# A change to a kernel

A Trainium2 kernel in raw Bass. Each change is traced through the code before it is run; then its result is given, and at the end why.

## The inputs

From the reference program:

~~~python
kernel_name = 'mk_gnn_ffn_d4_gnn_r8_9f68f3'
~~~

The reference program's inputs, by name, type and shape:

~~~text
x: float32 [2500, 256]
src: int32 [80000]
dst: int32 [80000]
L0_gnn_W_l: float32 [256, 256]
L0_gnn_W_r: float32 [256, 256]
L0_gnn_b_r: float32 [256]
L0_ffn_Wr: float32 [256, 8]
L0_ffn_br: float32 [8]
L0_ffn_W1: float32 [8, 256, 512]
L0_ffn_b1: float32 [8, 512]
L0_ffn_W2: float32 [8, 512, 256]
L0_ffn_b2: float32 [8, 256]
L0_ffn_gamma: float32 [256]
L0_ffn_beta: float32 [256]
L1_gnn_W: float32 [256, 256]
L1_gnn_b: float32 [256]
L1_gnn_gamma: float32 [256]
L1_gnn_beta: float32 [256]
L1_ffn_router_w1: float32 [256, 128]
L1_ffn_router_b1: float32 [128]
L1_ffn_router_w2: float32 [128, 6]
L1_ffn_router_b2: float32 [6]
L1_ffn_expert_w1: float32 [6, 256, 256]
L1_ffn_expert_b1: float32 [6, 256]
L1_ffn_expert_w2: float32 [6, 256, 256]
L1_ffn_expert_b2: float32 [6, 256]
L1_ffn_expert_w3: float32 [6, 256, 256]
L1_ffn_expert_b3: float32 [6, 256]
L2_gnn_W1: float32 [256, 1024]
L2_gnn_b1: float32 [1024]
L2_gnn_W2: float32 [1024, 256]
L2_gnn_b2: float32 [256]
L2_ffn_gamma: float32 [256]
L2_ffn_beta: float32 [256]
L2_ffn_Wr: float32 [256, 8]
L2_ffn_br: float32 [8]
L2_ffn_W1: float32 [8, 256, 512]
L2_ffn_b1: float32 [8, 512]
L2_ffn_W2: float32 [8, 512, 256]
L2_ffn_b2: float32 [8, 256]
L3_gnn_W: float32 [256, 64]
L3_gnn_Wl: float32 [4, 64]
L3_gnn_Wr: float32 [4, 64]
L3_gnn_b: float32 [64]
L3_ffn_Wr: float32 [256, 8]
L3_ffn_br: float32 [8]
L3_ffn_W1: float32 [8, 256, 256]
L3_ffn_b1: float32 [8, 256]
L3_ffn_g1: float32 [8, 256]
L3_ffn_be1: float32 [8, 256]
L3_ffn_m1: float32 [8, 256]
L3_ffn_v1: float32 [8, 256]
L3_ffn_W2: float32 [8, 256, 256]
L3_ffn_b2: float32 [8, 256]
L3_ffn_g2: float32 [8, 256]
L3_ffn_be2: float32 [8, 256]
L3_ffn_m2: float32 [8, 256]
L3_ffn_v2: float32 [8, 256]
L3_ffn_Wo: float32 [8, 256, 256]
L3_ffn_bo: float32 [8, 256]
~~~

## The kernel

This version passes the check below. Parts that the changes do not touch are left out, as marked.

~~~python
from contextlib import ExitStack
import concourse.bass as bass
from concourse import mybir
F32 = mybir.dt.float32
F32R = mybir.dt.float32r
F16 = mybir.dt.float16
I32 = mybir.dt.int32
ALU = mybir.AluOpType
ACT = mybir.ActivationFunctionType
AX = mybir.AxisListType
P = 128
N = 2500
D = 256
DK = D // P
NT = -(-N // P)
NP = NT * P
BLK = 512
NB = NP // BLK
TB = BLK // P
# ... lines 20 to 38 left out
Y_SCALE = 2048.0
AGG_SCALE = 2.0 / Y_SCALE
# ... lines 41 to 45 left out
DA = DO + 1
PW = 4 * DA
class Steps:
    def __init__(self, eng, sem, base=0):
        self.eng, self.sem, self.n = eng, sem, base
# ... lines 51 to 62 left out
def phase_setup(nc, m, x, src, dst):
    sem = nc.alloc_semaphore
# ... lines 65 to 69 left out
    with (
# ... lines 71 to 83 left out
        nc.psum_tensor("turn_ps", [P, 8, 4, P], F32) as ps,
# ... lines 85 to 209 left out
def prepare(nc, m, mats, all_stored, ahead):
    sem = nc.alloc_semaphore
# ... lines 212 to 221 left out
    with (
# ... lines 223 to 235 left out
        nc.sbuf_tensor("spare_low", [P, 2, NP], F16) as low,
        nc.psum_tensor("deg_ps", [P, 2, BLK], F32) as ps,
        nc.psum_tensor("deg_top_ps", [P, BLK], F32) as top_ps,
        nc.psum_tensor("spare_ps", [P, BLK], F32) as sps,
        nc.psum_tensor("turned_ps", [P, 4, BLK], F32) as tps,
        nc.Block() as block,
    ):
# ... lines 243 to 366 left out
        def _(act):
            def x_out(n):
                b, k = divmod(n, DK)
                act.wait_ge(x_turned, n + 1)
                act.activation(m.xT[:, k, b * BLK:(b + 1) * BLK], tps[:, n % 4, :], ACT.Copy).then_inc(x_copied, 1)
# ... lines 372 to 376 left out
            for i, (_w, out_sb) in enumerate(mats):
                act.wait_ge(w_turned, i + 1)
                act.activation(out_sb[:, :, :], tps[:, 2 * (i % 2):2 * (i % 2) + 2, 0:D], ACT.Copy).then_inc(w_copied, 1)
            for b in range(NB):
                act.wait_ge(spread, b + 1)
                act.activation(m.dinv_row[:, b * BLK:(b + 1) * BLK], ps[:, b % 2, :], ACT.Copy).then_inc(copied, 1)
def phase_counts(nc, m, mats):
    sem = nc.alloc_semaphore
# ... lines 385 to 390 left out
    with (
        nc.sbuf_tensor("x_st", [P, NT, 6], F32) as x_st,
        nc.sbuf_tensor("x_stat", [P, 3, NT], F32) as x_stat,
        nc.sbuf_tensor("turn_high", [P, 2, NT, P], F16) as high,
        nc.sbuf_tensor("turn_low", [P, 2, NT, P], F16) as low,
        nc.sbuf_tensor("count_row", [P, 2, 2, NP], F16) as row,
    ):
        with (
            nc.sbuf_tensor("hot_lo", [P, UN, SR * KW], F16) as hot_lo,
            nc.sbuf_tensor("hot_key", [P, UN, SR * KW], F16) as hot_key,
            nc.psum_tensor("count_ps", [P, 4, BLK], F32) as acc,
            nc.psum_tensor("cturn_ps", [P, 2, 2, BLK], F32) as tps,
            nc.Block() as block,
        ):
# ... lines 405 to 415 left out
            def _(dve):
# ... lines 417 to 441 left out
                mean, var, tmp = (x_stat[:, i, :] for i in range(3))
# ... lines 443 to 452 left out
            def _(pe):
# ... lines 454 to 456 left out
                def sums(t, q, i):
                    pe.wait_ge(low_out, t * QS + (q + 1))
                    pe.matmul(acc[:, q % 4, 0:KW], m.zeros16[:, :], m.numbers[:, 0:KW], start=True, stop=False,
                              skip_group_check=True)
# ... lines 461 to 468 left out
                def rest(t, u, q):
                    pe.wait_ge(high_out, t * QS + (q + 1))
                    pe.matmul(acc[:, q % 4, 0:KW].rearrange("p (s d) -> p s d", d=WD), m.less2_16[:, :],
                              high[:, u, :, q * WD:(q + 1) * WD], start=False, stop=True,
                              skip_group_check=True).then_inc(rest_mm, 1)
# ... lines 474 to 481 left out
                def tile(t, u, i, before):
                    for q in range(QS):
# ... lines 484 to 488 left out
                        else:
                            pe.matmul(acc[:, q % 4, 0:2], m.zeros16[:, :], m.numbers[:, 0:2], start=False, stop=False,
                                      skip_group_check=True).then_inc(rest_mm, 1)
# ... lines 492 to 504 left out
            def _(act):
                act.sem_inc(low_out, 4)
                act.sem_inc(row_out, 2)
                def copy_high(t, u, q):
                    act.wait_ge(rest_mm, t * QS + (q + 1))
                    act.activation(high[:, u, :, q * WD:(q + 1) * WD], acc[:, q % 4, 0:KW].rearrange("p (s d) -> p s d", d=WD),
                                   ACT.Copy, scale=0.5).then_inc(high_out, 1)
                def copy_low(t, u, q):
                    act.wait_ge(rest_mm, t * QS + (q + 2))
                    act.activation(low[:, u, :, q * WD:(q + 1) * WD], acc[:, q % 4, 0:KW].rearrange("p (s d) -> p s d", d=WD),
                                   ACT.Copy, scale=0.5).then_inc(low_out, 1)
                def copy_row(t, u, b, stored):
# ... lines 517 to 520 left out
                    act.activation(row[:, u, :, cut], tps[:, (u + b) % 2, :, :], ACT.Copy,
                                   accum_out=m.deg_part[:, ds(t, 1), b]).then_inc(row_out, 1)
                def tile(t, u, before, stored, rows_stored):
                    if stored is not None:
# ... lines 525 to 575 left out
def phase_norm(nc, m, name, src, out, outT=None, gamma=None, beta=None, scale=None, finish=None, kept=None, twice=False,
               ahead=None):
    sem = nc.alloc_semaphore
# ... lines 579 to 582 left out
    by_act = range(NB) if gamma is not None else range(NB - 2, NB) if outT is None else ()
    ahead_in = sem(f"{name}_ahead_in")
    with (
        nc.sbuf_tensor(f"{name}_st", [P, NT, 6], F32) as st,
        nc.sbuf_tensor(f"{name}_mean", [P, NT], F32) as mean,
        nc.sbuf_tensor(f"{name}_var", [P, NT], F32) as var,
        nc.sbuf_tensor(f"{name}_tmp", [P, NT], F32) as tmp,
        nc.sbuf_tensor(f"{name}_off", [P, NT], F32) as off,
        nc.sbuf_tensor(f"{name}_gb", [P, 2, D], F32) as gb,
        nc.psum_tensor(f"{name}_ps", [P, 4, TB, P], F32) as ps,
        nc.Block() as block,
    ):
        def part(a, b):
            return a[:, b * TB:(b + 1) * TB, :]
        @block.sync
        def _(sp):
            if gamma is not None:
                sp.dma_start(gb[:, 0, :], gamma.partition_broadcast(P)).then_inc(affine_in, 16)
            if beta is not None:
                sp.dma_start(gb[:, 1, :], beta.partition_broadcast(P)).then_inc(affine_in, 16)
            if ahead is not None:
# ... lines 604 to 606 left out
            if kept is not None:
                for b in range(NB):
                    sp.wait_ge(ready, (b + 1) * TB)
                    sp.dma_start(kept[b * BLK:(b + 1) * BLK, :].rearrange("(t p) d -> p t d", p=P),
                                 part(out, b)).then_inc(stored, 16)
                sp.wait_ge(stored, 16 * NB)
        @block.vector
        def _(dve):
# ... lines 615 to 619 left out
            stats_steps(own, dve, st, mean[:, :], var[:, :], tmp[:, :], twice)
# ... lines 621 to 623 left out
            if scale is not None:
                own.join(dve.tensor_tensor(tmp[:, :], tmp[:, :], scale[:, :], ALU.mult))
            if by_act:
                dve.scalar_tensor_tensor(off[:, :], mean[:, :], -1.0, tmp[:, :], ALU.mult, ALU.mult).then_inc(rooted, 1)
            for b in range(NB):
                for t in range(b * TB, (b + 1) * TB):
                    if b not in by_act:
                        dve.tensor_scalar(out[:, t, :], src[:, t, :], mean[:, t:t + 1], tmp[:, t:t + 1],
                                          ALU.subtract, ALU.mult).then_inc(ready, 1)
            if gamma is not None:
                dve.wait_ge(affine_in, 16 if beta is None else 32)
                ga, be = (gb[:, i:i + 1, :].to_broadcast([P, TB, D]) for i in range(2))
                for b in range(NB):
                    v, xv = part(out, b), part(m.x, b)
# ... lines 638 to 648 left out
        def _(act):
# ... lines 650 to 653 left out
            for b in by_act:
                for t in range(b * TB, (b + 1) * TB):
                    act.activation(out[:, t, :], src[:, t, :], ACT.Identity, bias=off[:, t:t + 1],
                                   scale=tmp[:, t:t + 1]).then_inc(normed, 1)
            if outT is not None:
                for b in range(NB):
                    for k in range(DK):
                        n = b * DK + k
                        act.wait_ge(turned, n + 1)
                        act.activation(outT[:, k, b * BLK:(b + 1) * BLK],
                                       ps[:, n % 4, :, :].rearrange("p q n -> p (q n)"), ACT.Copy).then_inc(turned_out, 1)
        @block.tensor
        def _(pe):
            if outT is not None:
                for b in range(NB):
                    pe.wait_ge(ready, (b + 1) * TB)
                    for k in range(DK):
                        n = b * DK + k
                        if n >= 4:
                            pe.wait_ge(turned_out, n - 3)
                        for q in range(TB):
                            mm = pe.transpose(ps[:, n % 4, q, :], out[:, b * TB + q, k * P:(k + 1) * P], m.ident[:, :])
                        mm.then_inc(turned, 1)
def phase_gather(nc, m, name, y, kind, first, row=None, w=None, w_self=None, bias=None, gamma=None, beta=None, kept=None, ahead=None, bn=None):
    sem = nc.alloc_semaphore
    at_in = [sem(f"{name}_at_in{i}") for i in range(2)]
    agg_mm, agg_out, lin_mm, lin_out, bias_in, selfed, y_high, y_low, low_in, low_used = (
        sem(f"{name}_{s}") for s in ("agg_mm", "agg_out", "lin_mm", "lin_out", "bias_in", "selfed", "y_high", "y_low",
# ... lines 682 to 697 stand in the diff
        nc.psum_tensor(f"{name}_lin2", [P, TB, D], F32) as lin2,
        nc.psum_tensor(f"{name}_nps", [P, DK, BLK], F32) as nps,
        nc.Block() as block,
    ):
        normed = kind != "keep"
        ROOTS = 2 if kind == "loop" else 1
        ahead_in = sem(f"{name}_ahead_in")
# ... lines 705 to 710 stand in the diff
                                         "affine_in", "stored"))
        x_out = m.xn if kind == "loop" else m.o
        def part(a, b):
            return a[:, b * TB:(b + 1) * TB, :]
        @block.sync
        def _(sp):
            def load_low(b):
# ... lines 718 to 723 stand in the diff
                sp.dma_start(bias_sb[:, :], bias.partition_broadcast(P)).then_inc(bias_in, 16)
            if gamma is not None:
                sp.dma_start(gb[:, 1, :], beta.partition_broadcast(P)).then_inc(affine_in, 16)
                sp.dma_start(gb[:, 0, :], gamma.partition_broadcast(P)).then_inc(affine_in, 16)
            def keep_rows(b):
                sp.wait_ge(ready, (b + 1) * TB)
                sp.dma_start(kept[b * BLK:(b + 1) * BLK, :].rearrange("(t p) d -> p t d", p=P),
                             part(x_out, b)).then_inc(stored, 16)
            if row is not None:
                sp.dma_start(bias_sb[:, :], row.partition_broadcast(P)).then_inc(bias_in, 16)
            for b in range(NB):
# ... lines 735 to 742 left out
                if bn is not None and b == BN_AT:
                    for i, vectors in enumerate(bn[0]):
                        for j, v in enumerate(vectors):
                            sp.dma_start(v_rows[:, i, j, :], v.rearrange("e (f p) -> (e f) p", p=P)).then_inc(bn_in, 16)
                if kept is not None and b >= 2:
                    keep_rows(b - 2)
            if bn is not None:
                sp.wait_ge(bn_dve, 3)
                for i, tile in enumerate(bn[1]):
                    sp.dma_start(tile, v_sb[:, i, 0:2, :]).then_inc(bn_kept, 16)
                sp.wait_ge(bn_kept, 32)
            if ahead is not None:
                sp.wait_ge(y_low, NB)
                for tile, src in ahead():
                    sp.dma_start(tile, src).then_inc(ahead_in, 16)
                sp.wait_ge(ahead_in, 16 * len(ahead()))
            if kept is not None:
                keep_rows(NB - 2)
                keep_rows(NB - 1)
# ... lines 762 to 767 stand in the diff
                pe.wait_ge(ready, (b + 1) * TB)
                pe.wait_ge(turned_out, b * DK)
                for k in range(DK):
                    for q in range(TB):
                        mm = pe.transpose(nps[:, k, q * P:(q + 1) * P], x_out[:, b * TB + q, k * P:(k + 1) * P], m.ident[:, :])
                    mm.then_inc(turned, 1)
            for b in range(NB):
# ... lines 775 to 780 stand in the diff
                        for j in range(5):
                            pe.transpose(lin[:, 2 * i, j * 16:(j + 1) * 16], v_rows[:, i, j, :],
                                         m.ident[0:16, 0:16]).then_inc(bn_turned, 1)
                last = [(NT - 1, 1)]
                for s in range(NT):
                    if normed and b and s == TURN_AT:
                        turn(b - 1)
                    if b == 0 and s % TB == 0:
                        pe.wait_ge(y_low, s // TB + 1)
                    for k in range(DK):
                        for part in range(2):
                            if (s, part) not in last:
                                pe.matmul(ps[:, k, :], y2[:, part, s, k * P:(k + 1) * P], columns(b, s),
                                          start=(s == 0 and part == 0), stop=False, skip_group_check=True)
                if kind == "loop":
                    for k in range(DK):
                        for q in range(TB):
                            for part in range(2):
                                pe.matmul(ps[:, k, q * P:(q + 1) * P], y2[:, part, b * TB + q, k * P:(k + 1) * P],
                                          m.half16[:, :], start=False, stop=False, skip_group_check=True)
                with pe.If(pe.value_load(m.has_low[0:1, 0:1], min_val=0, max_val=1) > 0):
                    pe.wait_ge(low_in, 16 * (b + 1))
                    for k in range(DK):
                        for s in range(NT):
                            for part in range(2):
                                mm = pe.matmul(ps[:, k, :], y2[:, part, s, k * P:(k + 1) * P], at_low[:, :, s, :],
                                               start=False, stop=False, skip_group_check=True)
                    mm.then_inc(low_used, 1)
                for k in range(DK):
                    for s, part in last:
                        mm = pe.matmul(ps[:, k, :], y2[:, part, s, k * P:(k + 1) * P], columns(b, s),
                                       start=False, stop=True, skip_group_check=True)
                mm.then_inc(agg_mm, 1)
# ... lines 814 to 831 stand in the diff
        def _(pool):
            if row is not None:
                pool.wait_ge(bias_in, 16)
                for b in range(NB):
                    xv = part(m.x, b)
                    pool.tensor_tensor(xv, xv, bias_sb[:, :].unsqueeze(1).to_broadcast([P, TB, D]), ALU.add)
        @block.scalar
        def _(act):
            def take_root(b, i):
# ... lines 841 to 843 left out
            def norm_part(b):
                take_root(b, 0)
                if kind == "loop":
                    act.wait_ge(off_made, b + 1)
                    for t in range(b * TB, (b + 1) * TB):
                        act.activation(m.o[:, t, :], m.o[:, t, :], ACT.Identity, bias=off[:, t:t + 1],
                                       scale=stat[:, 0, 2, t:t + 1]).then_inc(scaled, 1)
                    take_root(b, 1)
                for k in range(DK):
                    act.wait_ge(turned, b * DK + k + 1)
                    act.activation(m.xT[:, k, b * BLK:(b + 1) * BLK], nps[:, k, :], ACT.Copy).then_inc(turned_out, 1)
# ... lines 855 to 860 stand in the diff
                    act.activation(v_sb[:, i, 4, :], v_sb[:, i, 4, :], ACT.Sqrt).then_inc(bn_root, 1)
            if kind == "keep":
                return
# ... lines 864 to 874 stand in the diff
            for c in range(NB):
# ... lines 876 to 881 stand in the diff
            def stats(b, i, src):
                cut = slice(b * TB, (b + 1) * TB)
                for t in range(b * TB, (b + 1) * TB):
                    own.step(dve.bn_stats(st[:, i, t, :], src[:, t, :]))
                dve.wait_ge(own.sem, own.n)
                mean, var, tmp = (stat[:, i, j, cut] for j in range(3))
                stats_steps(own, dve, st[:, i, cut, :], mean, var, tmp, False)
                dve.sem_inc(want_root, 1)
                dve.wait_ge(root, b * ROOTS + i + 1)
                own.join(dve.reciprocal(tmp, var))
                return mean, tmp
            def scale_x(b, i):
                for t in range(b * TB, (b + 1) * TB):
                    dve.tensor_scalar(x_out[:, t, :], m.x[:, t, :], stat[:, i, 0, t:t + 1], stat[:, i, 2, t:t + 1],
                                      ALU.subtract, ALU.mult).then_inc(ready, 1)
            def add_to_x(b):
                v, xv = part(m.o, b), part(m.x, b)
                mean, tmp = stats(b, 0, m.o)
                dve.scalar_tensor_tensor(off[:, b * TB:(b + 1) * TB], mean, -1.0, tmp, ALU.mult, ALU.mult).then_inc(off_made, 1)
                dve.wait_ge(affine_in, 32)
                dve.wait_ge(scaled, (b + 1) * TB)
                ga, be = (gb[:, i:i + 1, :].to_broadcast([P, TB, D]) for i in range(2))
# ... lines 904 to 906 left out
            for b in range(NB):
                if kind == "keep":
                    dve.wait_ge(agg_mm, b + 1)
                    cut = slice(b * BLK, (b + 1) * BLK)
                    dve.scalar_tensor_tensor(m.xT[:, :, cut], ps[:, :, :], AGG_SCALE,
                                             m.dinv_row[:, cut].unsqueeze(1).to_broadcast([P, DK, BLK]), ALU.mult,
                                             ALU.mult).then_inc(agg_out, 1)
                    if bn is not None and b == BN_AT:
                        dve.wait_ge(bn_turned, 10)
                        for i in range(2):
                            own.join(dve.tensor_copy(v_sb[:, i, :, :].rearrange("p j r -> p (j r)"), lin[:, 2 * i, 0:80]))
                        dve.sem_inc(bn_dve, 1)
                        for i in range(2):
                            own.join(dve.tensor_scalar(v_sb[:, i, 4, :], v_sb[:, i, 4, :], 1e-3, None, ALU.add))
                        dve.sem_inc(bn_dve, 1)
                        dve.wait_ge(bn_root, 2)
                        for i in range(2):
                            b_, g_, be_, mu_, sd = (v_sb[:, i, j, :] for j in range(5))
                            own.join(dve.reciprocal(sd, sd))
                            own.join(dve.tensor_tensor(g_, g_, sd, ALU.mult))
                            own.join(dve.tensor_tensor(b_, b_, mu_, ALU.subtract))
                            own.join(dve.tensor_tensor(b_, b_, g_, ALU.mult))
# ... lines 929 to 934 stand in the diff
                    if kind == "mean":
                        own.join(dve.scalar_tensor_tensor(m.x[:, t, :], lin[:, q, :], m.inv_count[:, t:t + 1],
                                                          m.x[:, t, :], ALU.mult, ALU.add))
                        own.join(dve.tensor_tensor(m.x[:, t, :], lin2[:, q, :], m.x[:, t, :], ALU.add))
                        ins = dve.tensor_tensor(m.x[:, t, :], m.x[:, t, :], bias_sb[:, :], ALU.add)
                    else:
                        ins = dve.scalar_tensor_tensor(m.o[:, t, :], lin[:, q, :], m.dinv_loop[:, t:t + 1],
                                                       bias_sb[:, :], ALU.mult, ALU.add)
                ins.then_inc(lin_out, 1)
                dve.wait_ge(lin_out, b + 1)
                if kind == "loop":
# ... lines 946 to 948 left out
def softmax_steps(own, dve, exp, lg, top, tmp, T, EX):
# ... lines 950 to 952 left out
    own.join(dve.tensor_tensor(lg, lg, wide(top), ALU.subtract))
# ... lines 954 to 969 left out
def top2_weights(own, dve, exp, s):
    own.join(dve.tensor_tensor(s.d, s.m2, s.m1, ALU.subtract))
# ... lines 972 to 990 left out
def phase_routed(nc, m, name, kind, EX, wr, br, widths, mats, biases, bout, func, RB, held, wr1=None, br1=None):
    sem = nc.alloc_semaphore
# ... lines 993 to 995 left out
    NL = NH + 1
# ... lines 997 to 1013 left out
    r.w_in = [[sem(f"{name}_w{i}_in{u}") for u in range(2)] for i in range(NL)]
    KR = 1 if kind == "mlp" else DK
    r.pair_y = nc.dram_tensor(f"{name}_pair_y", (PAIRS + NPT * P, D), F32, kind="Internal").ap()
# ... lines 1017 to 1021 left out
    with ExitStack() as ctx:
        sb = lambda n, shape, dt=F32: ctx.enter_context(nc.sbuf_tensor(f"{name}_{n}", shape, dt))
# ... lines 1024 to 1028 left out
        with ExitStack() as wctx:
            wb = lambda n, shape, dt=F32: wctx.enter_context(nc.sbuf_tensor(f"{name}_{n}", shape, dt))
            r.w_stage = [wb(f"w{i}_in", [P, 2, KT[i], outs[i]]) for i in range(NL)]
            r.w_parts = [[wb(f"w{i}_{s}", [P, EX if held and i == NH else 2, KT[i], outs[i]], F32R)
                          for s in ("high", "low")] for i in range(NL)]
            with ExitStack() as rctx:
# ... lines 1035 to 1037 left out
                w1_sb = rb("w_hid", [P, DK, P]) if kind == "mlp" else None
                b1_sb = rb("b_hid", [P, 1]) if kind == "mlp" else None
                hid = rb("hid", [P, NP]) if kind == "mlp" else None
# ... lines 1041 to 1047 left out
                chosen = rb("chosen", [P, NT + 1, EX], F16)
                before, ones16 = rb("before", [P, P], F16), rb("ones16", [P, P], F16)
# ... lines 1050 to 1054 left out
                lo_no, hi_no, tile_no = rb("lo_no", [P, P], F16), rb("hi_no", [P, NPT], F16), rb("tile_no", [P, 2 * NT], F16)
# ... lines 1056 to 1060 left out
                at_lo, at_hi = rb("at_lo", [P, 2, NT], F16), rb("at_hi", [P, 2, NT], F16)
                lows = rb("lows", [P, 2 * NT, P], F16)
                highs = rb("highs", [P, 2 * NT, 2, NPT], F16)
                hit = rb("hit", [P, 2 * NT, NPT], F16)
# ... lines 1065 to 1070 left out
                router = 4 if kind == "mlp" else 2
                with nc.Block() as block:
                    @block.sync
                    def _(sp):
                        sp.dma_start(wr_sb[:, :, :], rows(wr)).then_inc(loaded, 16)
                        sp.dma_start(br_sb[:, :], br.partition_broadcast(P)).then_inc(loaded, 16)
                        if kind == "mlp":
# ... lines 1078 to 1094 left out
                    def _(pool):
# ... lines 1096 to 1115 left out
                        if held:
                            for e in range(EX):
                                pool.wait_ge(held_high, e + 1)
                                pool.tensor_tensor(r.w_parts[NH][1][:, e, :, :], r.w_stage[NH][:, e % 2, :, :],
                                                   r.w_parts[NH][0][:, e, :, :].bitcast(F32), ALU.subtract).then_inc(held_low, 1)
# ... lines 1121 to 1161 left out
                    def _(act):
# ... lines 1163 to 1168 left out
                        def split_held(lo, hi):
                            for e in range(lo, hi if held else lo):
                                act.wait_ge(held_in[e % 2], 16 * (e // 2 + 1))
                                act.activation(r.w_parts[NH][0][:, e, :, :], r.w_stage[NH][:, e % 2, :, :],
                                               ACT.Copy).then_inc(held_high, 1)
# ... lines 1174 to 1183 left out
                        act.activation(highs[:, :, 0, :], hit[:, :, :], ACT.Copy, scale=m.part_no[:, 0:1]).then_inc(hot_part, 1)
# ... lines 1185 to 1250 left out
def routed_blocks(nc, m, name, r, pair_w):
    sem = nc.alloc_semaphore
    EX, RT, RB, NBK, NH, FT, KT = r.EX, r.RT, r.RB, r.NBK, r.NH, r.FT, r.KT
# ... lines 1254 to 1261 left out
    w_high, w_low = ([sem(f"{name}_{s}{i}") for i in range(NH + 1)] for s in ("w_high", "w_low"))
# ... lines 1263 to 1276 left out
    with ExitStack() as ctx:
        sb = lambda n, shape, dt=F32: ctx.enter_context(nc.sbuf_tensor(f"{name}_{n}", shape, dt))
# ... lines 1279 to 1291 left out
        with nc.Block() as block:
            @block.sync
            def _(sp):
                def weights(i, b):
                    if b + 2 < NBK:
                        sp.wait_ge(w_low[i], b + 1)
# ... lines 1298 to 1335 left out
            def _(pe):
# ... lines 1337 to 1350 left out
                def layer(i, b):
                    src, low = (x_parts, x_low) if i == 0 else (h_parts[i - 1], h_low[i - 1])
                    pe.wait_ge(low, b + 1)
                    pe.wait_ge(w_low[i], b + 1)
# ... lines 1355 to 1363 left out
                def last(b):
                    if r.held:
                        expert[b] = pe.value_load(r.block_e[0:1, b:b + 1], min_val=0, max_val=EX - 1)
                    else:
                        pe.wait_ge(w_low[NH], b + 1)
# ... lines 1369 to 1382 left out
            def _(act):
                def weights(i, b):
# ... lines 1385 to 1389 left out
                    act.activation(r.w_parts[i][0][:, b % 2, :, :], r.w_stage[i][:, b % 2, :, :], ACT.Copy).then_inc(w_high[i], 1)
                def turn(b):
# ... lines 1392 to 1394 left out
                    act.activation(x_parts[0][:, b % 2, :, :], tps[:, b % TPB, :, :], ACT.Copy).then_inc(x_high, 1)
# ... lines 1396 to 1410 left out
            def _(dve):
                def weights(i, b):
                    dve.wait_ge(w_high[i], b + 1)
                    dve.tensor_tensor(r.w_parts[i][1][:, b % 2, :, :], r.w_stage[i][:, b % 2, :, :],
                                      r.w_parts[i][0][:, b % 2, :, :].bitcast(F32), ALU.subtract).then_inc(w_low[i], 1)
                def turn(b):
                    dve.wait_ge(x_high, b + 1)
                    dve.tensor_tensor(x_parts[1][:, b % 2, :, :], tps[:, b % TPB, :, :], x_parts[0][:, b % 2, :, :].bitcast(F32),
                                      ALU.subtract).then_inc(x_low, 1)
                def layer(i, b):
                    dve.wait_ge(h_act[i], (b + 1) * FT[i])
                    dve.tensor_tensor(h_parts[i][1][:, b % 2, :, :], h_sb[i][:, :, :], h_parts[i][0][:, b % 2, :, :].bitcast(F32),
                                      ALU.subtract).then_inc(h_low[i], 1)
# ... lines 1424 to 1444 left out
def phase_experts(nc, m, name, EX, func, widths, mats, biases, dest, picked=False, bn=None, loaded=0, dense=None, row=None):
    sem = nc.alloc_semaphore
    NH = len(widths)
    FT = [w // P for w in widths]
    KT = [DK] + FT
    NL = NH + 1
# ... lines 1451 to 1457 left out
    w_high, w_low = ([sem(f"{name}_{s}{u}") for u in range(2)] for s in ("w_high", "w_low"))
# ... lines 1459 to 1469 left out
    with ExitStack() as ctx:
        sb = lambda n, shape, dt=F32: ctx.enter_context(nc.sbuf_tensor(f"{name}_{n}", shape, dt))
# ... lines 1472 to 1482 left out
        w_parts = [[sb(f"w{i}_{s}", [P, 2, KT[i], outs[i]], F32R) for s in ("high", "low")] for i in range(NL)]
        h_parts = [[sb(f"h{i}_{s}", [P, 2, FT[i], BLK], F32R) for s in ("high", "low")] for i in range(NH)]
        PARTS = ((0, 0), (0, 1), (1, 0))
        if picked:
            r = Mem()
            wr_sb, br_sb = sb("wr", [P, DK, RX]), sb("br", [P, RX])
            lg, wd, mean = sb("lg", [P, 1, RX]), sb("wd", [P, 1, RX]), sb("mean", [P, DK])
# ... lines 1490 to 1498 left out
        row_sb, row_in = sb("row", [P, D]) if row is not None else None, sem(f"{name}_row_in")
# ... lines 1500 to 1509 left out
        def load_pair(eng, e2):
            for u in range(2):
# ... lines 1512 to 1524 left out
                else:
                    for i in range(NH):
                        eng.dma_start(b_sb[i][:, u, :, :], bn[i][:, :, ds(e * FT[i], FT[i])]).then_inc(b_in[u], 16)
        first_low = 1
        def low_weights(eng, e2, u, lo, hi=NL):
            eng.wait_ge(w_high[u], e2 * NL + hi)
            for i in range(lo, hi):
                eng.tensor_tensor(w_parts[i][1][:, u, :, :], w_sb[i][:, u, :, :], w_parts[i][0][:, u, :, :].bitcast(F32),
                                  ALU.subtract).then_inc(w_low[u], 1)
# ... lines 1534 to 1565 left out
        def _(pe):
            def layer0(e2, v):
                u, b = v // NB, v % NB
                n = e2 * per_pair + v
                if b == 0:
                    pe.wait_ge(w_low[u], (e2 + 1) * NL)
# ... lines 1572 to 1671 left out
        def _(act):
            for i in range(NH):
                act.sem_inc(h_act[i], FT[i])
            def hidden(i, e2, v):
# ... lines 1676 to 1683 left out
                for f in range(FT[i]):
                    act.wait_ge(h_mm[i], n * FT[i] + (f + 1 + (HC if i else 0)))
                    bias = b_sb[i][:, u, 0, f:f + 1]
                    scale = 1.0 if bn is None else b_sb[i][:, u, 1, f:f + 1]
# ... lines 1688 to 1690 left out
                    act.activation(h_parts[i][0][:, v % 2, f, 0:w], h_ps[i][:, f, 0:w], func, bias=bias,
                                   scale=scale).then_inc(h_act[i], 1)
            def high_weights(e2, u):
                act.wait_ge(w_in[u], (e2 + 1) * (16 * NL))
                for i in range(NL):
                    act.activation(w_parts[i][0][:, u, :, :], w_sb[i][:, u, :, :], ACT.Copy).then_inc(w_high[u], 1)
            def high_x(b):
                cut = slice(b * BLK, (b + 1) * BLK)
                act.activation(x_parts[0][:, :, cut], m.xT[:, :, cut], ACT.Copy).then_inc(x_high, 1)
            def turned_weights(b):
                act.wait_ge(wt_made, b + 1)
                act.activation(wT[:, b * TB:(b + 1) * TB, :].rearrange("p (a i) n -> p a (i n)", a=2),
                               y_ps[0:EX, 2:4, D:2 * D], ACT.Copy).then_inc(w_turned, 1)
# ... lines 1704 to 1720 left out
            if picked:
                act.activation(x_parts[0][:, 1, 0:N], m.xT[:, 1, 0:N], ACT.Copy, accum_out=mean[:, 1:2]).then_inc(x_high, 1)
                act.activation(x_parts[0][:, 0, 0:N], m.xT[:, 0, 0:N], ACT.Copy).then_inc(x_high, 1)
# ... lines 1724 to 1727 left out
                act.activation(w_row[0:RX, :], y_ps[0:RX, 1, D:D + P], ACT.Copy).then_inc(w_turned, 1)
# ... lines 1729 to 1744 left out
        def _(dve):
# ... lines 1746 to 1750 left out
            if picked:
# ... lines 1752 to 1761 left out
                dve.tensor_copy(mean_w[:, :, :], mean[:, :].unsqueeze(2).to_broadcast([P, DK, P])).then_inc(mean_in, 1)
# ... lines 1763 to 1783 left out
            def x_rest(b):
# ... lines 1785 to 1787 left out
                dve.tensor_tensor(x_parts[1][:, :, cut], m.xT[:, :, cut], x_parts[0][:, :, cut].bitcast(F32),
                                  ALU.subtract).then_inc(x_low, 1)
# ... lines 1790 to 1821 left out
            def low(i, e2, v):
                n = e2 * per_pair + v
                for f in range(FT[i]):
                    dve.wait_ge(h_act[i], (n + 1) * FT[i] + (f + 1))
                    w = width(v % NB)
                    dve.tensor_tensor(h_parts[i][1][:, v % 2, f, 0:w], h_sb[i][:, f, 0:w],
                                      h_parts[i][0][:, v % 2, f, 0:w].bitcast(F32), ALU.subtract).then_inc(h_low[i], 1)
# ... lines 1829 to 1861 left out
def phase_attention(nc, m, W, Wl, Wr, b):
# ... lines 1863 to 1869 left out
    sem = nc.alloc_semaphore
# ... lines 1871 to 1882 left out
    with ExitStack() as ctx:
        def sb(n, shape, dt=F32):
            return ctx.enter_context(nc.sbuf_tensor(f"att_{n}", shape, dt))
# ... lines 1886 to 1897 left out
        ps = ctx.enter_context(nc.psum_tensor("att_ps", [P, 8, BLK], F32))
# ... lines 1899 to 1902 left out
        part = [acc[:, i * NT * DA:(i + 1) * NT * DA].rearrange("p (t d) -> p t d", t=NT) for i in range(2)]
# ... lines 1904 to 1920 left out
        with nc.Block() as block:
# ... lines 1922 to 1936 left out
            def _(pool):
# ... lines 1938 to 1941 left out
                for i in range(1, 2 * H, 2):
# ... lines 1943 to 1945 left out
                    pool.tensor_tensor(xh[:, :, (2 * k + 1) * DA:(2 * k + 2) * DA], part[i % PARTS],
                                       xh[:, :, 2 * k * DA:(2 * k + 1) * DA], ALU.subtract).then_inc(low_done, 1)
            @block.tensor
            def _(pe):
# ... lines 1950 to 1971 left out
                pe.transpose(ps[0:H, 0, 0:P], peak[:, 0:H], m.ident[:, :]).then_inc(peaks_turned, 1)
# ... lines 1973 to 1979 left out
                pe.matmul(ps[:, 1, 0:H], m.ones[0:H, :], peak[0:H, H:2 * H], start=True, stop=True).then_inc(peak_mm, 1)
            @block.scalar
            def _(act):
                for c in range(NB):
                    cut = slice(c * BLK, (c + 1) * BLK)
                    act.wait_ge(xl_mm, c + 1)
                    act.activation(xlT[:, cut], ps[0:DO, c % 2, :], ACT.Copy).then_inc(xl_out, 1)
                    act.wait_ge(el_mm, c + 1)
                    act.activation(el_row[:, cut], ps[0:H, 2 + c % 2, :], ACT.Copy).then_inc(el_out, 1)
# ... lines 1989 to 1991 left out
                for i in range(2 * H):
                    act.wait_ge(weighted, i + 1)
                    h, k = i // 2, i % 2
                    act.activation(X[h // GRP][:, :, h % GRP, 2 * k * DA:(2 * k + 1) * DA], part[i % PARTS],
                                   ACT.Copy).then_inc(high_done, 1)
# ... lines 1997 to 2053 left out
        with nc.Block() as block:
# ... lines 2055 to 2130 left out
            def _(act):
                def evict(it, u):
# ... lines 2133 to 2140 left out
                    if u == 0:
                        act.activation(sums[:, it % 2, :, u, :], banks[:, :, 0:PW], ACT.Copy).then_inc(evicted, 1)
                        return
                    h = it // NB * GRP + u - 1
                    for q in range(TB):
                        t = it % NB * TB + q
                        act.activation(sums[:, it % 2, q, u, 0:2 * DA], banks[:, q, 0:2 * DA], ACT.Copy,
                                       scale=s_g[:, t, h:h + 1])
                    act.activation(sums[:, it % 2, :, u, 2 * DA:PW], banks[:, :, 2 * DA:PW], ACT.Copy).then_inc(evicted, 1)
                def exps(it):
                    act.wait_ge(rs_made, it + 1)
                    for q in range(TB):
                        for u in range(GRP):
                            act.activation(fin[:, q, u, :], o[:, q, u, 0:DO], ACT.Copy,
                                           scale=rs[:, 1, q, u:u + 1]).then_inc(fin_scaled, 1)
                    act.wait_ge(fin_done, it + 1)
                    act.activation(neg[:, :, :, :], fin[:, :, :, :], ACT.Exp).then_inc(exp_done, 1)
                for it in range(IT):
                    for t in range(NT):
# ... lines 2160 to 2163 left out
                        act.activation(plain[:, n % ARING, :], A[:, t, :], ACT.Copy).then_inc(plain_a, 1)
# ... lines 2165 to 2212 left out
def program(nc, i, out, upto=99):
# ... lines 2214 to 2217 left out
    with ExitStack() as ctx:
        def sb(name, shape, dt=F32):
            return ctx.enter_context(nc.sbuf_tensor(name, shape, dt))
        m.x = sb("x_tok", [P, NT, D])
        m.xT = sb("x_feat", [P, DK, NP])
# ... lines 2223 to 2272 left out
        constants = [nc.dram_tensor(f"bn_kept{n}", (P, 2, 16), F32, kind="Internal").ap() for n in range(2)]
        phases = [
# ... lines 2275 to 2289 left out
            lambda: phase_gather(nc, m, "g2", m.xn, "keep", first, i["L2_gnn_b2"],
                                 ahead=lambda: [(v[:, u, :, :], w(u)) for v, w in zip(weight_views(m, [FH]), mats2) for u in range(2)],
                                 bn=(vectors, constants)),
# ... lines 2293 to 2301 left out
            lambda: phase_experts(nc, m, "e4", 8, ACT.Relu, [256, 256],
                                  mats3,
                                  [i["L3_ffn_b1"], i["L3_ffn_b2"]], m.x, loaded=1, dense=(i["L3_ffn_Wr"], i["L3_ffn_br"], i["L3_ffn_bo"]),
                                  bn=constants),
# ... lines 2306 to 2328 left out
~~~

## The check

Each version is built for the chip and then run in the instruction-level simulator with its race detector on. The run must end, and the outputs must be finite and agree with the reference within bounds. A version can fail by a data race, a semaphore race, a deadlock, NaN or inf, wrong values, a read of memory that it has not written, or a refusal by the build. The simulator fills memory that was never written with NaN and refuses most reads of bytes that still belong to an earlier tile.

## Change 1, to the kernel above

~~~diff
--- before.py
+++ after.py
@@ -682,16 +682,17 @@
                                      "low_in", "low_used"))
     with (
         nc.sbuf_tensor(f"{name}_at", [P, 2, TB, NT, P], F16) as at,
-        nc.sbuf_tensor(f"{name}_at_low", [P, TB, NT, P], F16) as at_low,
+        nc.sbuf_tensor(f"{name}_at_low", [P, TB, NT, P if kind != "mean" else 1], F16) as at_low,
         nc.sbuf_tensor(f"{name}_y", [P, 2, NT, D], F16) as y2,
-        nc.sbuf_tensor(f"{name}_agg", [P, DK, BLK], F32) as agg,
-        nc.sbuf_tensor(f"{name}_self", [P, DK, BLK], F32) as own_x,
+        nc.sbuf_tensor(f"{name}_agg", [P, 2, DK, BLK], F32R) as agg,
+        nc.sbuf_tensor(f"{name}_self", [P, 2, DK, BLK if kind == "mean" else 1], F32R) as own_x,
+        nc.sbuf_tensor(f"{name}_w", [P, 2, 2, DK, D], F32R) as w_parts,
         nc.sbuf_tensor(f"{name}_bias", [P, D], F32) as bias_sb,
         nc.sbuf_tensor(f"{name}_st", [P, 2, NT, 6], F32) as st,
         nc.sbuf_tensor(f"{name}_stat", [P, 2, 3, NT], F32) as stat,
         nc.sbuf_tensor(f"{name}_off", [P, NT], F32) as off,
-        nc.sbuf_tensor(f"{name}_gb", [P, 2, D], F32) as gb,
-        nc.sbuf_tensor(f"{name}_vr", [16, 2, 5, P], F32) as v_rows,
+        nc.sbuf_tensor(f"{name}_gb", [P, 2, D if kind == "loop" else 1], F32) as gb,
+        nc.sbuf_tensor(f"{name}_vr", [16, 2, 5, P if bn is not None else 1], F32) as v_rows,
         nc.sbuf_tensor(f"{name}_v", [P, 2, 5, 16], F32) as v_sb,
         nc.psum_tensor(f"{name}_ps", [P, DK, BLK], F32) as ps,
         nc.psum_tensor(f"{name}_lin", [P, TB, D], F32) as lin,
@@ -705,6 +706,10 @@
         bn_in, bn_turned, bn_dve, bn_root, bn_kept = (
             sem(f"{name}_{n}") for n in ("bn_in", "bn_turned", "bn_dve", "bn_root", "bn_kept"))
         BN_AT = 2
+        w_high, w_low, agg_low, self_low = (sem(f"{name}_{n}") for n in ("w_high", "w_low", "agg_low", "self_low"))
+        weights = [v for v in (w, w_self) if v is not None]
+        if kind == "mean":
+            at_low = y[:, :, :].rearrange("p t d -> p (t d)").bitcast(F16).rearrange("p (q s n) -> p q s n", q=TB, s=NT)
         TURN_AT = 18 if kind == "loop" else 14
         want_root, root, off_made, scaled, ready, turned, turned_out, affine_in, stored = (
             sem(f"{name}_{n}") for n in ("want_root", "root", "off_made", "scaled", "ready", "turned", "turned_out",
@@ -718,6 +723,8 @@
                 with sp.If(sp.value_load(m.has_low[0:1, 0:1], min_val=0, max_val=1) > 0):
                     if b:
                         sp.wait_ge(low_used, b)
+                    else:
+                        sp.wait_ge(y_low, NB)
                     sp.dma_start(at_low[:, :, :, :].rearrange("p q s n -> p q (s n)"),
                                  m.AT_low[b * TB:(b + 1) * TB, :, :].rearrange("t p n -> p t n")).then_inc(low_in, 16)
             if bias is not None:
@@ -762,6 +769,14 @@
                 sp.wait_ge(stored, 16 * NB)
         @block.tensor
         def _(pe):
+            def linear(out, x, i, part):
+                for q in range(TB):
+                    for k in range(DK):
+                        for wp in range(2 - part):
+                            mm = pe.matmul(out[:, q, :], x[:, part, k, q * P:(q + 1) * P], w_parts[:, i, wp, k, :],
+                                           start=(part == 0 and k == 0 and wp == 0 and q % 2 == 0), stop=(part == 1 and k == DK - 1),
+                                           skip_group_check=True)
+                return mm
             def columns(b, s):
                 return at[:, b % 2, :, s, :] if b else first[:, :, s, :]
             def turn(b):
@@ -775,6 +790,8 @@
                 if b:
                     pe.wait_ge(at_in[b % 2], 16 * (b // 2 + (b % 2)))
                     pe.wait_ge(agg_out, b)
+                    if kind != "keep":
+                        pe.wait_ge(agg_low, b)
                 if bn is not None and b == BN_AT:
                     pe.wait_ge(bn_in, 160)
                     for i in range(2):
@@ -814,18 +831,17 @@
                 if kind == "keep":
                     continue
                 pe.wait_ge(lin_out, b)
+                if b == 0:
+                    pe.wait_ge(w_low, len(weights))
                 if kind == "mean":
                     pe.wait_ge(selfed, b + 1)
-                    for q in range(TB):
-                        for k in range(DK):
-                            pe.matmul(lin2[:, q, :], own_x[:, k, q * P:(q + 1) * P], w_self[:, k, :],
-                                      start=(k == 0), stop=(k == DK - 1))
+                    linear(lin2, own_x, 1, 0)
+                    pe.wait_ge(self_low, b + 1)
+                    linear(lin2, own_x, 1, 1)
                 pe.wait_ge(agg_out, b + 1)
-                for q in range(TB):
-                    for k in range(DK):
-                        mm = pe.matmul(lin[:, q, :], agg[:, k, q * P:(q + 1) * P], w[:, k, :],
-                                       start=(k == 0), stop=(k == DK - 1))
-                mm.then_inc(lin_mm, 1)
+                linear(lin, agg, 0, 0)
+                pe.wait_ge(agg_low, b + 1)
+                linear(lin, agg, 0, 1).then_inc(lin_mm, 1)
             if normed:
                 turn(NB - 1)
         @block.gpsimd
@@ -855,6 +871,8 @@
             for c in range(NB):
                 act.activation(y2[:, 0, c * TB:(c + 1) * TB, :], y[:, c * TB:(c + 1) * TB, :], ACT.Copy,
                                scale=Y_SCALE).then_inc(y_high, 1)
+            for i, v in enumerate(weights):
+                act.activation(w_parts[:, i, 0, :, :], v[:, :, :], ACT.Copy).then_inc(w_high, 1)
             if bn is not None:
                 act.wait_ge(bn_dve, 2)
                 for i in range(2):
@@ -864,11 +882,11 @@
             for b in range(NB):
                 act.wait_ge(lin_mm, b)
                 if kind == "mean":
-                    act.activation(own_x[:, :, :], m.xT[:, :, b * BLK:(b + 1) * BLK], ACT.Copy).then_inc(selfed, 1)
+                    act.activation(own_x[:, 0, :, :], m.xT[:, :, b * BLK:(b + 1) * BLK], ACT.Copy).then_inc(selfed, 1)
                 if b:
                     norm_part(b - 1)
                 act.wait_ge(agg_mm, b + 1)
-                act.activation(agg[:, :, :], ps[:, :, :], ACT.Copy, scale=AGG_SCALE).then_inc(agg_out, 1)
+                act.activation(agg[:, 0, :, :], ps[:, :, :], ACT.Copy, scale=AGG_SCALE).then_inc(agg_out, 1)
             norm_part(NB - 1)
         @block.vector
         def _(dve):
@@ -876,6 +894,10 @@
                 dve.wait_ge(y_high, c + 1)
                 dve.scalar_tensor_tensor(y2[:, 1, c * TB:(c + 1) * TB, :], y[:, c * TB:(c + 1) * TB, :], Y_SCALE,
                                          y2[:, 0, c * TB:(c + 1) * TB, :], ALU.mult, ALU.subtract).then_inc(y_low, 1)
+            for i, v in enumerate(weights):
+                dve.wait_ge(w_high, i + 1)
+                dve.tensor_tensor(w_parts[:, i, 1, :, :], v[:, :, :], w_parts[:, i, 0, :, :].bitcast(F32),
+                                  ALU.subtract).then_inc(w_low, 1)
             if bias is not None:
                 dve.wait_ge(bias_in, 16)
             own = Steps(dve, sem(f"{name}_dve"))
@@ -929,6 +951,13 @@
                             own.join(dve.tensor_tensor(b_, b_, be_, ALU.add))
                         dve.sem_inc(bn_dve, 1)
                     continue
+                if kind == "mean":
+                    dve.wait_ge(selfed, b + 1)
+                    dve.tensor_tensor(own_x[:, 1, :, :], m.xT[:, :, b * BLK:(b + 1) * BLK], own_x[:, 0, :, :].bitcast(F32),
+                                      ALU.subtract).then_inc(self_low, 1)
+                dve.wait_ge(agg_out, b + 1)
+                dve.scalar_tensor_tensor(agg[:, 1, :, :], ps[:, :, :], AGG_SCALE, agg[:, 0, :, :].bitcast(F32), ALU.mult,
+                                         ALU.subtract).then_inc(agg_low, 1)
                 dve.wait_ge(lin_mm, b + 1)
                 for q in range(TB):
                     t = b * TB + q
~~~

### Trace

1. The hunks in order.
- Allocations: `at_low` shrinks for "mean", `agg` and `own_x` become two-part F32R, `w_parts` is new, and `gb` and `v_rows` shrink by kind.
- Names: adds semaphores `w_high, w_low, agg_low, self_low` and the list `weights`. For "mean", `at_low` becomes an F16 view of `y`.
- SP: `load_low(0)` also waits `y_low >= NB`.
- PE: new `linear`, a wait `agg_low >= b`, a wait `w_low`, and three-product linear layers into `lin` and `lin2`.
- ACT: writes the high parts of the weights, of `own_x` and of `agg`.
- DVE: writes the low parts of the same three.

2. Sizes. NT = 20, NP = 2560, NB = 5, TB = 4, DK = 2. `y` is 20·256·4 = 20480 bytes per partition, if it has the shape that `y[:, c * TB:(c + 1) * TB, :]` implies. The view of 4·20·128 F16 elements is also 20480 bytes, so the reshape is exact.

3. Does SBUF still fit? Old total per partition: 40960 + 20480 + 20480 + 4096 + 4096 + 1024 + 960 + 480 + 80 + 2048 + 5120 + 640 = 100464.
- "mean": 40960 + 160 + 20480 + 8192 + 8192 + 8192 + 1024 + 960 + 480 + 80 + 8 + 40 + 640 = 89408.
- "loop": 40960 + 20480 + 20480 + 8192 + 16 + 8192 + 1024 + 960 + 480 + 80 + 2048 + 40 + 640 = 103592.
- "keep": the same as "loop" but with `gb` 8 and `v_rows` 5120, so 106632 − 1000 = 105632.

Growth is 3128 and 5168 bytes for two kinds. The persistent list is partly left out, so the full total cannot be formed. This stays a moderate risk, as do the four extra semaphores per call against the 256 on the core, of which some are reserved.

4. Do the shrunken buffers get used at full width? `own_x` is touched only under `kind == "mean"`. `v_rows` is touched only under `bn is not None`. `gb` is read only in `add_to_x`, whose `off_made` and `scaled` pair with the loop branch of `norm_part`. The DMAs into `gb` run under `gamma is not None`, and the one printed gather call ("keep") passes no gamma. The other calls are left out.

5. Aliasing `at_low` onto `y`. Writers and readers of those bytes: ACT reads `y` for `y2[:, 0]` (`y_high`), and DVE reads `y` for `y2[:, 1]` after `wait_ge(y_high, c + 1)`, then increments `y_low`. SP waits `y_low >= 5` before the first low DMA, which covers both readers. Later loads wait `low_used >= b`. "mean" writes `m.x` and, through `scale_x`, `m.o`. If `y` were `m.o` there would be a clash, but the call is left out. "loop" writes `m.xn` as `x_out` and "keep" has `ahead` gated on `y_low`; neither is aliased. Nothing printed shows a conflict.

6. Can the new SP wait hang? `y_low` needs only `y_high`, and `y_high` needs no DMA from this phase in the printed lines. It reaches 5 on its own.

7. Weight split. ACT writes `w_parts[:, i, 0]` and increments `w_high`. DVE waits `w_high >= i + 1`, writes `w_parts[:, i, 1]` and increments `w_low`. PE at b = 0 waits `w_low >= len(weights)`: 2 for "mean", 1 for "loop". "keep" hits `continue` first. Index 0 is `w` and index 1 is `w_self`, which matches `linear(lin, agg, 0, ..)` and `linear(lin2, own_x, 1, ..)`.

8. Accumulation in `linear`. `lin` is [P, 4, 256] F32, 4096 bytes, two banks: q = 0, 1 in one and q = 2, 3 in the next.
- Part 0, q = 0, k = 0, wp = 0 has start and clears the bank's bits. q = 0 then adds three more products.
- q = 1 begins with start false. Is its bit stale from the previous block? The PSUM page of the Trainium skill states that a starting matmul clears the bits of the whole 2 KiB bank on the written quadrants. M = 128 covers all four, so q = 1 overwrites and then adds.
- q = 2 starts the second bank and q = 3 behaves like q = 1.
- Part 1 has no start, so it adds low × high weight, with stop at k = 1.

The sum is hi·hi + hi·lo + lo·hi for each q, with no clear in between. The bank-sharing groups use disjoint columns.

9. `ps` readers. ACT reads `ps` after `agg_mm >= b + 1` and increments `agg_out`. DVE waits `agg_out >= b + 1` and reads `ps`, so the two do not collide in a bank. PE's next block waits `agg_out >= b` and `agg_low >= b` before its first write of `ps`. At b = 1 both must be 1; at b = 4 both must be 4. DVE has one PSUM input and one SBUF input, which is legal.

10. Reuse of `agg`. ACT in block b first waits `lin_mm >= b`. PE increments that only after `wait_ge(agg_low, b)` for the previous block and after its last reads of `agg`. So ACT overwrites `agg[:, 0]` after DVE and PE have finished with it. DVE overwrites `agg[:, 1]` only after `agg_out >= b + 1`, downstream of the same `lin_mm`.

11. Reuse of `own_x` and `m.xT`. ACT writes `own_x[:, 0]` after `lin_mm >= b`. PE passed `self_low >= b` before that increment, so the old DVE read is over. DVE reads `m.xT` block b before `self_low` = b + 1. For b < NB - 1, `norm_part(b)` writes that block in ACT trip b + 1, after `lin_mm >= b + 1`; `norm_part(NB - 1)` comes after the loop, behind `want_root`, which DVE raises after `lin_mm >= NB`. That chain orders the read before the write.

12. Deadlock, b = 0. ACT: `selfed` = 1, waits `agg_mm >= 1`, then `agg_out` = 1. DVE: waits `selfed`, `self_low` = 1, waits `agg_out`, `agg_low` = 1, waits `lin_mm >= 1`. PE: aggregates, then `selfed`, `self_low`, `agg_out`, `agg_low`, then `lin_mm` = 1. All are met.

Middle, b = 2. DVE ends trip 1 with its statistics and `ready` = 8, for which ACT's `norm_part(1)` supplies roots. ACT raises `selfed` = 3 before `norm_part(1)`. PE needs `agg_low >= 2`, given in DVE trip 1, and reaches `turn(1)` on `ready` = 8. ACT's copies of `nps` follow, then `agg_out` = 3, then DVE's `agg_low` = 3.

Last, b = 4: the same, then `turn(4 - 1)` inside the trip and `turn(NB - 1)` after it, matched by `norm_part(NB - 1)`. No cycle appears.

13. Operands. Both matmul operands are F32R, written by ACT or DVE with F32R output, as `phase_experts` does. The moving width is 256 and one output fits a bank. `part` inside `linear` is a parameter, so PE's loop variable of that name does not interfere.

14. Weighing. The printed ordering closes throughout. What remains is space for "keep" and "loop", the semaphore total, and the unprinted "mean" call. The riskiest new access is DVE's second read of `ps`, closed by `pe.wait_ge(agg_low, b)`. The forecast is a pass.

Verdict before the run: it passes the check (chance of passing: 82 in 100).

### Result

The version passed the check.

## Why change 1 passed

A near version was refused by the build:

~~~text
AssertionError: ran out of SBUF while allocating tensor g0_st (dt.float32[128, 2, 20, 6]); need 960B, have 736B (base=228608, top=229344)
  line 2351, in kernel: program(nc, views, out)
  line 2337, in program: phase()
  line 2302, in <lambda>: lambda: phase_gather(nc, m, "g0", m.xn, "mean", first0, None, m.wl, m.wr, i["L0_gnn_b_r"]),
  line 691, in phase_gather: nc.sbuf_tensor(f"{name}_st", [P, 2, NT, 6], F32) as st,
~~~

From that version to this one:

~~~diff
--- before.py
+++ after.py
@@ -683,8 +683,8 @@
     with (
         nc.sbuf_tensor(f"{name}_at", [P, 2, TB, NT, P], F16) as at,
-        nc.sbuf_tensor(f"{name}_at_low", [P, TB, NT, P], F16) as at_low,
+        nc.sbuf_tensor(f"{name}_at_low", [P, TB, NT, P if kind != "mean" else 1], F16) as at_low,
         nc.sbuf_tensor(f"{name}_y", [P, 2, NT, D], F16) as y2,
         nc.sbuf_tensor(f"{name}_agg", [P, 2, DK, BLK], F32R) as agg,
-        nc.sbuf_tensor(f"{name}_self", [P, 2, DK, BLK], F32R) as own_x,
+        nc.sbuf_tensor(f"{name}_self", [P, 2, DK, BLK if kind == "mean" else 1], F32R) as own_x,
         nc.sbuf_tensor(f"{name}_w", [P, 2, 2, DK, D], F32R) as w_parts,
         nc.sbuf_tensor(f"{name}_bias", [P, D], F32) as bias_sb,
@@ -709,4 +709,6 @@
         w_high, w_low, agg_low, self_low = (sem(f"{name}_{n}") for n in ("w_high", "w_low", "agg_low", "self_low"))
         weights = [v for v in (w, w_self) if v is not None]
+        if kind == "mean":
+            at_low = y[:, :, :].rearrange("p t d -> p (t d)").bitcast(F16).rearrange("p (q s n) -> p q s n", q=TB, s=NT)
         TURN_AT = 18 if kind == "loop" else 14
         want_root, root, off_made, scaled, ready, turned, turned_out, affine_in, stored = (
@@ -722,4 +724,6 @@
                     if b:
                         sp.wait_ge(low_used, b)
+                    else:
+                        sp.wait_ge(y_low, NB)
                     sp.dma_start(at_low[:, :, :, :].rearrange("p q s n -> p q (s n)"),
                                  m.AT_low[b * TB:(b + 1) * TB, :, :].rearrange("t p n -> p t n")).then_inc(low_in, 16)
@@ -771,5 +775,5 @@
                         for wp in range(2 - part):
                             mm = pe.matmul(out[:, q, :], x[:, part, k, q * P:(q + 1) * P], w_parts[:, i, wp, k, :],
-                                           start=(part == 0 and k == 0 and wp == 0), stop=(part == 1 and k == DK - 1),
+                                           start=(part == 0 and k == 0 and wp == 0 and q % 2 == 0), stop=(part == 1 and k == DK - 1),
                                            skip_group_check=True)
                 return mm
~~~

Space was the tightest place. The near version stopped at `g0_st`: 960 B needed, 736 B left. Its seven earlier buffers in `phase_gather` sum to 107520 B, 20480 of them `at_low`, and the base was 228608. For "mean" this version allocates `at_low` with a last dimension of 1, 160 B, which frees 20320 B. The buffers from `st` on need 2208 B, a shortfall of 1472 B, so this covers it.

The low tiles now use `y`. The message's call shows `y` is `m.xn`, while "mean" writes `m.x` and `m.o`. Both conversions read `y` before `y_low` reaches 5, and `sp.wait_ge(y_low, NB)` holds the first DMA until then.

The narrow `own_x` also matters for "keep". Of the outer use at `g0`, 228608 − 107520 = 121088 B, the turned weights (6144 B) are freed before "keep", so "keep" ends at about 221600 of 229344; the full `own_x` would add 8176 B and overflow (not run).

The near version also had `start` true for every `q`. By the PSUM page, q = 1's start clears q = 0's bits in the shared bank, so q = 0's part 1 would overwrite its sum. `q % 2 == 0` prevents this; the build stopped first, so that fault was not run.

On a chip. No chip run of this version is shown, and a pass in the simulator leaves that open.

The trace in hindsight. The forecast was right. Steps 5, 8 and 9 decided the ordering: the `y_low` gate, one start per bank, and the `agg_low` wait before `ps` is rewritten. Step 3 is false for "keep": "106632 − 1000 = 105632". The listed buffers sum to 106632, so the growth is 6168 B, not 5168. The result settles step 3's doubts about space and semaphore count for the build. Step 5 left the "mean" call open as left out; the near version's message prints it, with `m.xn` as `y` and no gamma. Step 3 left the outer allocations open; the message's base gives about 121088 B before the phase's own buffers. The message's top, 229344 B, is an address close to the SBUF page's 224 KiB active, and the page's about 208 KiB usable is that less the 16 KiB DMA scratch; the allocator's figure decides the build.

To carry over. When operands are split into high and low parts, add up SBUF for each kind the function serves, and gate any reused buffer on its last reader. Where accumulation groups stay open together in one PSUM bank and the same quadrants, on disjoint columns, check that no matmul there but the first has `start`.
